# A change to a kernel

A Trainium2 kernel in raw Bass. Each change is traced through the code before it is run; then its result is given, and at the end why.

## The inputs

From the reference program:

~~~python
kernel_name = 'mk_gnn_resnorm_d2_gnn_r32_d7d7f8'
~~~

The reference program's inputs, by name, type and shape:

~~~text
x: float32 [3125, 256]
src: int32 [50000]
dst: int32 [50000]
L0_gnn_W0: float32 [256, 512]
L0_gnn_b0: float32 [256]
L0_gnn_W1: float32 [256, 512]
L0_gnn_b1: float32 [256]
L1_gnn_W_self: float32 [256, 256]
L1_gnn_W_neigh: float32 [256, 256]
~~~

## The kernel

This version passes the check below. Parts that the changes do not touch are left out, as marked.

~~~python
from contextlib import ExitStack
import concourse.bass as bass
from concourse import mybir
N, E, F = 3125, 50000, 256
P = 125
NT = N // P
CH = E // P
PARTS = ((0, 112), (112, P))
BOTH = 16 * len(PARTS)
SLAB = N + 3
G = 4
W = 25
# ... lines 13 to 20 left out
FILLS = len(SETS)
# ... lines 22 to 36 left out
NSC = 8
# ... lines 38 to 56 left out
def gnn(nc, x, src, dst, w0, b0, w1, b1, wself, wneigh, out):
    ctx = ExitStack()
    with ctx:
# ... lines 60 to 64 left out
        class Arena:
            def __init__(self, at, end):
                self.at, self.end = (at + 31) // 32 * 32, end
            def __call__(self, name, shape, dt):
# ... lines 69 to 71 left out
                t = nc.alloc_sbuf_tensor_at(name, shape, dt, offset=self.at)
                self.at += (size + 31) // 32 * 32
                assert self.at <= self.end, (name, self.at, self.end)
                return t
        keep = Arena((nc.sbuf_base + 31) // 32 * 32, nc.sbuf_usable_end)
        ct_at = keep.at
# ... lines 78 to 82 left out
        scales = keep("scales", [128, 2 * NSC], F32)
        unscale = keep("unscale", [128, 8], F32)
        rdeg = [keep(f"rdeg{l}", [P, NT], F32) for l in range(2)]
# ... lines 86 to 90 left out
        shared_at = keep.at
        bld = Arena(shared_at, nc.sbuf_usable_end)
        hots_at = bld.at
# ... lines 94 to 125 left out
        bound = held[5]("bound", [1, NSC], F32)
        bound2 = held[5]("bound2", [1, NSC], F32)
        svi = held[5]("svi", [1, 8], I32)
        sbits = held[5]("sbits", [1, 8], I32)
        srow = held[5]("srow", [1, 2 * NSC], F32)
# ... lines 131 to 147 left out
        before = pre("before", [EG, EQ, QN], F16)
# ... lines 149 to 175 left out
        own_in = [lay(f"own_in{i}", [P, F], F32) for i in range(2)]
        t2 = [lay(f"t2_{i}", [P, F], F32) for i in range(2)]
        part = [lay(f"part{i}", [128, 2 * F], F16) for i in range(2)]
        tr_sb = [lay(f"tr_sb{i}", [128, 4, 128], F16) for i in range(2)]
        own_st = lay("own_st", [P, F], F32)
        tree_at = lay.at
# ... lines 182 to 184 left out
        m8_at = lay.at
# ... lines 186 to 209 left out
        bank = [pair[i // 2][:, 4 * (i % 2):4 * (i % 2) + 4, :].rearrange("p w c -> p (w c)") for i in range(4)]
        bank += [ctx.enter_context(nc.psum_tensor(f"bank{i}", [128, 512], F32)) for i in range(4, 8)]
        tr16 = [bank[4 + i][:, :].bitcast(F16).rearrange("p (k c) -> p k c", c=128) for i in range(2)]
        xp = bank[7][:, 0:2 * P].rearrange("p (c n) -> p c n", c=2)
        agg, dense = bank[0:3], bank[3:5]
# ... lines 215 to 234 left out
        slab_ready, part_zeroed, eye_added, deg_summed = sem("slab_ready"), sem("part_zeroed"), sem("eye_added"), sem("deg_summed")
# ... lines 236 to 245 left out
        own_loaded, own_biased = [sem("own_loaded0"), sem("own_loaded1")], sem("own_biased")
        deg_split, deg_done, deg_ready = sem("deg_split"), sem("deg_done"), sem("deg_ready")
        agg_done, t2_ready = sem("agg_done"), sem("t2_ready")
        hi_ready, lo_ready = sem("hi_ready"), sem("lo_ready")
# ... lines 250 to 259 left out
        dve_step, act_step, pool_step = sem("dve_step"), sem("act_step"), sem("pool_step")
        def halves(i):
            if i < 2:
                out = w_parts[0][:, i].rearrange("p q (a f) -> p q a f", a=2)
                return out[:, 0], out[:, 1], w_t[1][:, i::2, :], scales[:, 4:5]
            at = (i - 2) * F
            out = w_parts[1][:, :, :, at:at + F]
            return out[:, :, 0, :], out[:, :, 1, :], (ws_nat, wn_nat)[i - 2][:, :, :], scales[:, 3 + i:4 + i]
# ... lines 268 to 271 left out
        def _(sp):
# ... lines 273 to 293 left out
            def store_own(t):
                sp.wait_ge(own_copied, t + 2)
                sp.dma_start(own_dram[t], own[:, t % 2, 0:F]).then_inc(own_stored[t % 2], 16)
            for t in range(NT - 1):
                for o in OWN[t]:
                    store_own(o)
                store_slab(t)
                if 3 < t < 6:
                    sp.wait_ge(w_split, 2 * t - 6)
                    sp.dma_start(wparts_dram[t - 4], w_parts[t - 4][:, :, :, :].rearrange("p h q f -> p (h q f)")
                                 ).then_inc(w_stored, 16)
            for o in OWN[NT - 1]:
                store_own(o)
            def load_w(l):
                sp.dma_start(w_lay[:, :, :, :].rearrange("p h q f -> p (h q f)"), wparts_dram[l]).then_inc(w_in[l], 16)
            def load_bias(l, b):
                sp.dma_start(bias_sb[:, :], b.rearrange("(o f) -> o f", o=1).broadcast_to([P, F])
                             ).then_inc(bias_loaded[l], 16)
            def load_own(l, T):
                k = l * NT + T
                if k > 1:
                    sp.wait_ge(t2_ready, k - 1)
                if l:
                    sp.wait_ge(own1_stored, 16 * T + 16)
                else:
                    sp.wait_ge(own_stored[T % 2], 16 * (T // 2 + 2))
                sp.dma_start(own_in[k % 2][:, :], (own_dram, own1_dram)[l][T]).then_inc(own_loaded[k % 2], 16)
            def turn(i):
                sp.wait_ge(y_ready if i >= NT else lo_ready, i % NT + 1)
                if i > 1:
                    sp.wait_ge(mm_done, i - 1)
                sp.dma_start_transpose(tr_sb[i % 2][:, :, :], part[i % 2][:, :]).then_inc(turned[i % 2], 16)
            def store_own1(T):
                sp.wait_ge(own1_copied, T + 1)
                sp.dma_start(own1_dram[T], own_st[:, :]).then_inc(own1_stored, 16)
            sp.wait_ge(tr_done, 4 * (NT - 1) + 1)
            load_own(0, 0)
            load_bias(0, b0)
            load_own(0, 1)
            store_slab(NT - 1)
            sp.wait_ge(w_stored, 32)
            sp.wait_ge(own_done, NT)
            load_w(0)
            for T in range(NT):
                if T + 2 < NT:
                    load_own(0, T + 2)
                turn(T)
                if T:
                    store_own1(T - 1)
            def load_x(T):
                if T > 1:
                    sp.wait_ge(x_read, T - 1)
                sp.dma_start(x_in[T % 2][:, :], x_t[T]).then_inc(x_in_loaded[T % 2], 16)
            def load_c(T):
                if T >= CR:
                    sp.wait_ge(c_loaded[T % CR], BOTH * (T // CR))
                for lo, hi in PARTS:
                    sp.dma_start(region[home(T)][lo:hi, 0:N], c_dram[T, lo:hi, :]).then_inc(c_loaded[T % CR], 16)
            def store_z(T):
                sp.wait_ge(z_copied, T + 1)
                sp.dma_start(z_dram[T], z_st[T % 2][:, :]).then_inc(z_stored[T % 2], 16)
            sp.wait_ge(slab_stored[0], BOTH * 13)
            sp.wait_ge(slab_stored[1], BOTH * 12)
            sp.wait_ge(deg_done, NT)
            load_x(0)
            load_x(1)
            sp.wait_ge(own_biased, NT)
            load_bias(1, b1)
            load_own(1, 0)
            load_own(1, 1)
            store_own1(NT - 1)
            sp.wait_ge(mm_done, NT)
            load_w(1)
            for T in range(NT):
                if T:
                    turn(NT + T - 1)
                    sp.wait_ge(agg_done, NT + T + 1)
                    load_c(T - 1)
                if T + 2 < NT:
                    load_own(1, T + 2)
                    load_x(T + 2)
                if T > 1:
                    store_z(T - 2)
            turn(2 * NT - 1)
            store_z(NT - 2)
            store_z(NT - 1)
            sp.wait_ge(z_stored[0], 16 * 13)
            sp.wait_ge(z_stored[1], 16 * 12)
            def load_z(g):
                sp.dma_start(zt[:, g * ZG:(g + 1) * ZG, :], z_dram[g * ZG:(g + 1) * ZG].rearrange("t p f -> p t f")
                             ).then_inc(z_loaded[g], 16)
            load_z(0)
            sp.wait_ge(sp_ready, NT)
            load_c(NT - 1)
            for g in range(1, NT // ZG):
# ... lines 389 to 394 left out
        def _(pool):
# ... lines 396 to 440 left out
            def step(ins):
                steps[0] += 1
                ins.then_inc(pool_step, 1)
                pool.wait_ge(pool_step, steps[0])
            def split_a0(t):
# ... lines 446 to 449 left out
                nc.gpsimd.tensor_tensor(xs[:, t, F:2 * F], a0, xs[:, t, 0:F], ALU.subtract).then_inc(a0_split, 1)
# ... lines 451 to 453 left out
            def add_bias(k):
                pool.wait_ge(own_loaded[k % 2], 16 * (k // 2 + 1))
                nc.gpsimd.tensor_tensor(own_in[k % 2][:, :], own_in[k % 2][:, :], bias_sb[:, :], ALU.add).then_inc(own_biased, 1)
            for done in tr_free:
                pool.wait_ge(done, 2 * NT + 1)
            pool.wait_ge(a0_split, NT + 2)
            for i, t in enumerate(part):
                nc.gpsimd.memset(t[96:128, :], 0.0).then_inc(part_zeroed, 1)
                pool.wait_ge(part_zeroed, i + 1)
            pool.wait_ge(bias_loaded[0], 16)
            nc.gpsimd.tensor_tensor(bias_sb[:, :], bias_sb[:, :], scales[0:P, 1:2].broadcast_to([P, F]), ALU.mult
# ... lines 465 to 468 left out
            def y_low(T):
                pool.wait_ge(y_high, T + 1)
                out = part[(NT + T) % 2][0:P, :]
                nc.gpsimd.tensor_tensor(out[:, F:2 * F], t2[(NT + T) % 2][:, :], out[:, 0:F], ALU.subtract).then_inc(y_ready, 1)
            def sp_low(T):
                pool.wait_ge(sp_high, T + 1)
                nc.gpsimd.tensor_tensor(xs[:, T, F:2 * F], work[T % 2][:, :], xs[:, T, 0:F], ALU.subtract).then_inc(sp_ready, 1)
# ... lines 476 to 487 left out
        def _(dve):
            done = [0]
            def step(ins):
                done[0] += 1
                ins.then_inc(dve_step, 1)
                dve.wait_ge(dve_step, done[0])
            v = nc.vector
            def whole_part(out, given, size, step):
                step(v.tensor_scalar(out, given, 1.0 / size, 0.5 / size - 0.5, ALU.mult, ALU.add))
                step(v.tensor_scalar(out, out, ROUND, -ROUND, ALU.add, ALU.add))
            def noted(ins):
                done[0] += 1
                ins.then_inc(dve_step, 1)
                return done[0]
# ... lines 502 to 510 left out
            step(v.tensor_scalar(rest[:, :], edges_f[:, 1], 1.0 / QW, 0.5 / QW - 0.5, ALU.mult, ALU.add))
            step(v.tensor_scalar(quint[:, 0:EW], rest[:, :], ROUND, -ROUND, ALU.add, ALU.add))
            v.scalar_tensor_tensor(rest[:, :], quint[:, 0:EW], -float(QW), edges_f[:, 1], ALU.mult, ALU.add).then_inc(pieces_in, 1)
            dve.wait_ge(floats_ready, 2)
            whole_part(block_no[:, :], edges_f[:, 0], P, step)
            v.scalar_tensor_tensor(row_no[:, :], block_no[:, :], -float(P), edges_f[:, 0], ALU.mult, ALU.add).then_inc(pieces_in, 1)
            dve.wait_ge(pieces_in, 2)
            v.scalar_tensor_tensor(slot_no[:, :], block_no[:, :], float(QW), rest[:, :], ALU.mult, ALU.add).then_inc(pieces_in, 1)
# ... lines 519 to 522 left out
            def unpack(k):
                lo, hi = PICKS[k]
                dve.wait_ge(row_copied, k + 1)
                step(v.scalar_tensor_tensor(held_row[:, :, lo:hi], row[:, :, lo:hi], float(PACK * PACK - PACK), row[:, :, lo:hi],
                                            ALU.is_lt, ALU.mult))
                step(v.tensor_tensor(fold[:, lo:hi], held_row[:, 0, lo:hi], held_row[:, 1, lo:hi], ALU.add))
                step(v.tensor_scalar(row_key[:, lo:hi], fold[:, lo:hi], 1.0 / PACK, -0.49, ALU.mult, ALU.add))
                v.tensor_scalar(row_key[:, lo:hi], row_key[:, lo:hi], ROUND, -ROUND, ALU.add, ALU.add).then_inc(cols_ready, 1)
                dve.wait_ge(cols_ready, 2 * k + 1)
                v.scalar_tensor_tensor(row_src[:, lo:hi], row_key[:, lo:hi], -float(PACK), fold[:, lo:hi],
                                       ALU.mult, ALU.add).then_inc(cols_ready, 1)
# ... lines 534 to 551 left out
            for l in range(2):
                for h in range(2):
                    at = 6 + 2 * l + h
                    v.tensor_reduce(stat[:, at:at + 1], w_nat[:, l, h, :], X, ALU.add, apply_absolute_value=True).then_inc(w_sums, 1)
# ... lines 556 to 574 left out
            def general_table():
                count = [0]
                def step(ins):
                    count[0] += 1
                    ins.then_inc(slow_step, 1)
                    dve.wait_ge(slow_step, count[0])
# ... lines 581 to 585 left out
                step(v.scalar_tensor_tensor(key[:, :, :], hi_f[:, 1], float(NT * W - W), by_chunk[1], ALU.mult, ALU.add))
                step(v.scalar_tensor_tensor(srcp[:, :, :], hi_f[:, 0], -float(P), by_chunk[0], ALU.mult, ALU.add))
                step(v.scalar_tensor_tensor(key[:, :, :], hi_f[:, 0], float(W), key[:, :, :], ALU.mult, ALU.add))
# ... lines 589 to 591 left out
                for j in range(2):
                    for g in range(EQ):
                        last = v.tensor_scalar(wdiag[:, j, g, :], identf[0:EG, 0:EG], wlim[:, j, g:g + 1], None, ALU.mult)
# ... lines 595 to 603 left out
                step(v.scalar_tensor_tensor(cover2[:, :], bank[3][0:P, 0:CH], wcol[:, :], cover[:, :], ALU.is_ge, ALU.mult))
                step(v.tensor_tensor(cover3[:, :], cover2[:, :], rev_f[:, :], ALU.mult))
                step(v.tensor_tensor(cover4[:, :], cover2[:, :], inc_f[:, :], ALU.mult))
                step(v.tensor_reduce(lim[:, 0:1], cover3[:, :], X, ALU.max))
                step(v.tensor_reduce(lim[:, 1:2], cover4[:, :], X, ALU.max))
                step(v.tensor_scalar(lim[:, 2:3], lim[:, 0:1], -1.0, float(CH), ALU.mult, ALU.add))
                step(v.tensor_tensor(lim[:, 3:4], lim[:, 1:2], lim[:, 2:3], ALU.subtract))
                step(v.tensor_scalar(lim[:, 4:5], lim[:, 3:4], 1.0 / G, (G - 1.0) / G + 0.5 / G - 0.5, ALU.mult, ALU.add))
# ... lines 612 to 618 left out
                step(v.tensor_tensor_scan(rows[:, 1, 1:NW + 1], rows[:, 3, 0:NW], rows[:, 2, 0:NW], 0.0, ALU.mult, ALU.add))
# ... lines 620 to 638 left out
            def bounds():
                count = [0]
                def step(ins):
                    count[0] += 1
                    ins.then_inc(bound_step, 1)
                    dve.wait_ge(bound_step, count[0])
                dve.wait_ge(stat_row, 1)
                step(v.tensor_copy(sv[:, :, :], bank[6][0:1, 0:2 * NST].rearrange("p (a b) -> p a b", a=2)))
                step(v.tensor_scalar(sv[:, 0, 0:3].bitcast(I32), sv[:, 0, 0:3].bitcast(I32), 0.5, float((127 << 22) + (16 << 23)),
                                     ALU.mult, ALU.add))
                step(v.tensor_tensor(bound[:, :], sv[:, 0, 0::2], sv[:, 0, 1::2], ALU.max))
                step(v.tensor_tensor(bound[:, 0:1], bound[:, 0:1], bound[:, 1:2], ALU.max))
                step(v.scalar_tensor_tensor(bound[:, 1:2], bound[:, 0:1], bound[:, 3:4], bound[:, 7:8], ALU.mult, ALU.add))
                step(v.tensor_tensor(bound[:, 7:8], bound[:, 1:2], bound[:, 4:5], ALU.mult))
                step(v.tensor_tensor(sparse_sum[:, :], sv[:, 1, 12:13], sv[:, 1, 13:14], ALU.add))
                step(v.tensor_scalar(bound[:, 2:3], sparse_sum[:, :], 1.01 * F ** 0.5, None, ALU.mult))
                step(v.tensor_scalar(bound[:, 5:6], bound[:, 5:6], 1.0, None, ALU.add))
                step(v.tensor_scalar(bound2[:, :], bound[:, :], 1e-13, None, ALU.max))
                step(v.tensor_scalar(svi[:, 0:NSC], bound2[:, :].bitcast(I32), 0x7F800000, None, ALU.bitwise_and))
                step(v.tensor_scalar(sbits[:, 0:NSC], svi[:, 0:NSC], -1.0, float(268 << 23), ALU.mult, ALU.add))
                step(v.tensor_copy(srow[:, 0:NSC], sbits[:, 0:NSC].bitcast(F32)))
                v.tensor_scalar(srow[:, NSC:2 * NSC], svi[:, 0:NSC].bitcast(F32), 2.0 ** -14, None, ALU.mult).then_inc(scale_row, 1)
            def scales_out():
                dve.wait_ge(scale_psum, 1)
                v.tensor_copy(scales[:, :], bank[6][:, 32:32 + 2 * NSC]).then_inc(scale_ready, 1)
                dve.wait_ge(scale_ready, 1)
                v.tensor_tensor(unscale[:, 0:2], scales[:, NSC:NSC + 2], scales[:, NSC + 3:NSC + 5], ALU.mult
                                ).then_inc(unscale_ready, 1)
                v.tensor_scalar(unscale[:, 2:4], scales[:, NSC + 5:NSC + 7], 1.0 / YS, None, ALU.mult
                                ).then_inc(unscale_ready, 1)
                dve.wait_ge(unscale_ready, 2)
                v.tensor_tensor(unscale[:, 4:6], unscale[:, 0:2], scales[:, 1:NSC:6], ALU.mult).then_inc(unscale_ready, 1)
                v.tensor_tensor(unscale[:, 6:7], unscale[:, 3:4], scales[:, 2:3], ALU.mult).then_inc(unscale_ready, 1)
            def w_low(i):
                dve.wait_ge(w_hi, i + 1)
                hi, lo, w, by = halves(i)
                v.scalar_tensor_tensor(lo, w, by, hi, ALU.mult, ALU.subtract).then_inc(w_split, 1)
            def tr_copy(t, g):
                dve.wait_ge(tr_done, 4 * t + g + 1)
                v.tensor_copy(ct[:, TG0[g]:TG0[g] + TG[g], t, :], tr16[1][0:P, 0:TG[g], 0:PC]).then_inc(tr_free[1], 1)
            def general_hots(w):
                first = dve.value_load(table[0:1, 0, ds(w, 1)], min_val=0, max_val=CH)
                g0 = dve.value_load(table[0:1, 1, ds(w, 1)], min_val=0, max_val=NW * CH)
                g1 = dve.value_load(table[0:1, 1, ds(w + 1, 1)], min_val=0, max_val=NW * CH)
                off = woff[:, ds(w, 1)]
                with dve.Fori(g0, g1) as j:
                    chunk = nc.s_assert_within((j - g0) * G + first, 0, CH,
                                               skip_runtime_bounds_check_because="groups cover whole chunks up to the padding")
                    for k in range(G):
                        dve.wait_ge(jobs_done, j * G + k + 1)
                        v.tensor_scalar(src_hot[k][:, 0:P], iota16[0:P, 0:P], srcp_t[:, ds(chunk + k, 1)], None,
                                        ALU.is_equal)
                        v.tensor_scalar(key_hot[k][:, :], iota16[0:P, :], off, key_t[:, ds(chunk + k, 1)], ALU.add,
                                        ALU.is_equal).then_inc(hot_ready, 1)
            def sum_tree(T):
                count = [8 * T]
                def step(ins):
                    count[0] += 1
                    ins.then_inc(tree_step, 1)
                    dve.wait_ge(tree_step, count[0])
                quint = [region[T][:, 5 * PC * k:5 * PC * (k + 1)] for k in range(5)]
                step(v.tensor_tensor(tree[:, :], quint[0], quint[1], ALU.add))
                for k in range(2, 5):
                    step(v.tensor_tensor(tree[:, :], tree[:, :], quint[k], ALU.add))
                step(v.tensor_tensor(tree2[:, :], tree[:, 0:2 * PC], tree[:, 2 * PC:4 * PC], ALU.add))
                step(v.tensor_tensor(tree2[:, 0:PC], tree2[:, 0:PC], tree[:, 4 * PC:5 * PC], ALU.add))
                step(v.tensor_tensor(tree2[:, 0:PC], tree2[:, 0:PC], tree2[:, PC:2 * PC], ALU.add))
                if T > 1:
# ... lines 707 to 717 stand in the diff
                for t in range(1, NT):
                    more = t + 1 < NT
                    if more:
                        quick_hots(t + 1, 0)
                    if t == 1:
                        largest_x(3)
                    if t == 2:
                        dve.wait_ge(cols_copied, 4)
                        bound_rows()
                    tr_copy(t - 1, 1)
                    if 3 < t < 6:
                        w_low(2 * t - 8)
                    if more:
                        quick_hots(t + 1, 1)
                    if t == 1:
                        largest_w()
                    if t == 3:
                        scales_out()
                    if 3 < t < 6:
                        w_low(2 * t - 7)
                    if more:
                        quick_hots(t + 1, 2)
                    if t == 2:
                        bounds()
                    if more:
                        quick_hots(t + 1, 3)
# ... lines 744 to 750 stand in the diff
                largest_x(3)
                largest_w()
                bound_rows()
                bounds()
                scales_out()
                for u in range(WT):
                    general_hots(u)
                for i in range(4):
                    w_low(i)
                with dve.Fori(1, NT) as t:
                    for u in range(WT):
# ... lines 762 to 802 stand in the diff
            step(v.tensor_scalar(rdeg_dst[:, :], rdeg_dst[:, :], 1.0, None, ALU.max))
            step(v.reciprocal(rdeg_dst[:, :], rdeg_dst[:, :]))
            step(v.tensor_scalar(rdeg_dst[:, :], rdeg_dst[:, :], scales[0:P, NSC + 2:NSC + 3], None, ALU.mult))
            def largest(T, r):
                b = T % 2
                if r == 0:
                    dve.wait_ge(hn_ready, T + 1)
                    if T > 1:
                        dve.wait_ge(sp_ready, T - 1)
                else:
                    dve.wait_ge(dve_step, replaced[T])
                found[T] = noted(v.max(m8[b][:, :], (work if r else hn)[b][:, :]))
            def replace(T, r):
                b = T % 2
                dve.wait_ge(dve_step, found[T])
                replaced[T] = noted(v.match_replace(work[b][:, :], m8[b][:, :], (work if r else hn)[b][:, :], NEG))
            def keep_largest(T):
                b = T % 2
                dve.wait_ge(dve_step, replaced[T])
                v.scalar_tensor_tensor(work[b][:, :], work[b][:, :], NEG, hn[b][:, :], ALU.is_equal, ALU.mult
                                       ).then_inc(sparse_ready, 1)
            found, replaced = {}, {}
            for T in range(NT):
                b, K = T % 2, T - 3
                t = t2[(NT + T) % 2]
                half = first_half(1, T)
                if K >= 0:
                    largest(K, 0)
                dve.wait_ge(dve_step, half)
                second_half(1, T)
                if K >= 0:
                    replace(K, 0)
                dve.wait_ge(x_in_loaded[b], 16 * (T // 2 + 1))
                dve.wait_ge(t2_ready, NT + T + 1)
                v.scalar_tensor_tensor(t[:, :], t[:, :], 0.0, x_in[b][:, :], ALU.max, ALU.add).then_inc(x_read, 1)
                if K >= 0:
                    largest(K, 1)
                dve.wait_ge(x_read, T + 1)
                stats = noted(v.bn_stats(st6[b][:, :], t[:, :]))
                if K >= 0:
                    replace(K, 1)
                dve.wait_ge(dve_step, stats)
                v.bn_aggr(mv[b][:, :], st6[b][:, :]).then_inc(var_ready, 1)
                if K >= 0:
# ... lines 847 to 850 left out
                root = noted(v.reciprocal(sd[b][:, 1:2], sd[b][:, 0:1]))
                if K >= 0:
                    replace(K, 3)
                dve.wait_ge(dve_step, root)
                v.tensor_scalar(t[:, :], t[:, :], mv[b][:, 0:1], sd[b][:, 1:2], ALU.subtract, ALU.mult).then_inc(normed, 1)
# ... lines 856 to 862 left out
            for T in range(NT):
# ... lines 864 to 866 left out
                step(v.scalar_tensor_tensor(z, ps[0:P, 0:F], rdeg_dst[:, T:T + 1], z, ALU.mult, ALU.add))
                v.scalar_tensor_tensor(z, ps[0:P, F:2 * F], rdeg_dst[:, T:T + 1], z, ALU.mult, ALU.add).then_inc(n3_read, 1)
# ... lines 869 to 872 left out
                step(v.reciprocal(sd[b][:, 1:2], sd[b][:, 0:1]))
                v.tensor_scalar(z, z, mv[b][:, 0:1], sd[b][:, 1:2], ALU.subtract, ALU.mult).then_inc(o_ready, 1)
        @block.scalar
        def _(act):
# ... lines 877 to 964 left out
            def own_copy(t, par, m):
# ... lines 966 to 968 left out
                a.activation(own[:, par, :], bank[6][0:P, :], ACT.Copy, scale=scales[0:P, 1:2]).then_inc(own_copied, 1)
# ... lines 970 to 1014 left out
                    w_high(i)
                for m0, m1 in ((0, HELD // 2), (HELD // 2, NT // 2)):
                    if m0:
                        act.wait_ge(w_stored, 32)
                    with act.Fori(m0, m1) as m:
                        t = m * 2 + 1
                        for par, tt in ((1, t), (0, t + 1)):
                            for u in range(WT):
                                win_copy(tt, par, u)
                                if u < 4:
                                    tr_copy(tt - 1, u)
                                if u == 1:
                                    own_t(tt - 1)
                                if u == 4:
                                    own_copy(tt - 1, 1 - par, m)
                for g in range(4):
                    tr_copy(NT - 1, g)
            act.wait_ge(matched_ready, 1)
            total = act.value_load(matched[0:1, 0:1], min_val=0, max_val=E)
            with act.If(total > E - 1):
                quick_copies()
            with act.If(total < E):
                square_x(2)
                act.wait_ge(win_read, FILLS - 1)
                act.wait_ge(table_ready, 1)
                copies()
                own_t(NT - 1)
                own_copy(NT - 1, 0, NT // 2)
            def part_free(i):
                if i > 1:
                    act.wait_ge(turned[i % 2], 16 * (i // 2))
            def h_high(T):
                act.wait_ge(t2_ready, T + 1)
                part_free(T)
                a.activation(part[T % 2][0:P, 0:F], t2[T % 2][:, :], ACT.Relu).then_inc(hi_ready, 1)
            def own1_out(T):
                act.wait_ge(mm_done, T + 1)
                if T:
                    act.wait_ge(own1_stored, 16 * T)
                ps = dense[T % 2]
                a.activation(own_st[:, :], ps[0:P, 0:F], ACT.Copy, scale=unscale[0:P, 1:2]).then_inc(own1_copied, 1)
                a.activation(a1[:, T, 0:F], ps[0:P, F:2 * F], ACT.Copy, scale=unscale[0:P, 5:6]).then_inc(a1_hi, 1)
            def degree(T, k):
                lo, hi = DG[k]
# ... lines 1059 to 1064 stand in the diff
            act.wait_ge(own_stored[1], 16 * 13)
            act.wait_ge(a0_split, NT + 2)
            act.wait_ge(own_done, NT)
            for free in tr_free:
                act.wait_ge(free, 2 * NT + 1)
            for k in range(len(DG)):
                degree(0, k)
# ... lines 1072 to 1080 stand in the diff
                if T:
# ... lines 1082 to 1089 stand in the diff
                ps = dense[(NT + T) % 2]
                if T > 1:
                    act.wait_ge(sparse_ready, T - 1)
                a.activation(hn[T % 2][:, :], ps[0:P, F:2 * F], ACT.Copy, scale=unscale[0:P, 6:7]).then_inc(hn_ready, 1)
                if T > 1:
                    act.wait_ge(z_stored[T % 2], 16 * (T // 2))
                a.activation(z_st[T % 2][:, :], ps[0:P, 0:F], ACT.Copy, scale=unscale[0:P, 2:3]).then_inc(z_copied, 1)
            def root(T):
                act.wait_ge(var_ready, T + 1)
                a.activation(sd[T % 2][:, 0:1], mv[T % 2][:, 1:2], ACT.Sqrt, bias=epsy[:, :], scale=1.0 / YS ** 2
                             ).then_inc(sd_ready, 1)
            def y_high_part(T):
                act.wait_ge(normed, T + 1)
                part_free(NT + T)
                a.activation(part[(NT + T) % 2][0:P, 0:F], t2[(NT + T) % 2][:, :], ACT.Copy).then_inc(y_high, 1)
            def sp_high_part(T):
                act.wait_ge(sparse_ready, T + 1)
                a.activation(xs[:, T, 0:F], work[T % 2][:, :], ACT.Copy).then_inc(sp_high, 1)
            for T in range(NT):
                if T > 1:
                    dense_out(T - 2)
                root(T)
                y_high_part(T)
                if T > 2:
                    sp_high_part(T - 3)
            dense_out(NT - 2)
            sp_high_part(NT - 3)
            dense_out(NT - 1)
            sp_high_part(NT - 2)
            sp_high_part(NT - 1)
            for T in range(NT):
                act.wait_ge(var3, T + 1)
                a.activation(sd[T % 2][:, 0:1], mv[T % 2][:, 1:2], ACT.Sqrt, bias=epsb[:, :]).then_inc(sd3, 1)
        @block.tensor
        def _(pe):
            mm = nc.tensor.matmul
            def keep_clock(b, n):
                for _i in range(n):
                    mm(b[:, :], warm[:, 0:128], warm[:, 128:640], start=True, stop=True, skip_group_check=True)
            pe.wait_ge(warm_ready, 1)
            keep_clock(bank[3], 14)
            for g in range(EQ):
                pe.wait_ge(before_ready, g + 1)
                for out, lo, hi in ((bank[0], 0, 4 * P), (bank[1], 4 * P, QN)):
# ... lines 1134 to 1150 left out
            for k, (lo, hi) in enumerate(PICKS):
                for blk in range(2):
                    out = both[1][:, blk, 0:hi - lo] if k else bank[4][:, blk * hi:(blk + 1) * hi]
                    mm(out, ones_row[:, :], minus_row[:, lo:hi], start=True, stop=False, skip_group_check=True)
                    for g in range(EQ):
# ... lines 1156 to 1158 left out
                        at = (g + blk) * P
                        for n, m in enumerate((quint, piece[:, 0], piece[:, 1])):
                            last = mm(out, m[:, at:at + 128], pick[:, g, lo:hi],
# ... lines 1162 to 1167 left out
            def fill(t, f):
# ... lines 1169 to 1172 left out
                if n >= 2:
                    t2, f2 = divmod(n - 2, FILLS)
                    if f2 == FILLS - 1:
                        pe.wait_ge(slab_ready, t2 + 1)
                    else:
                        pe.wait_ge(win_read, (FILLS - 1) * t2 + f2 + 1)
# ... lines 1179 to 1220 left out
            def scales_b():
                pe.wait_ge(scale_row, 1)
                mm(bank[6][:, 32:32 + 2 * NSC], onesf[:, :], srow[:, :], start=True, stop=True).then_inc(scale_psum, 1)
# ... lines 1224 to 1292 left out
                    par = (t - 1) % 2
                    own = OWN[t]
                    fill(t, 0)
                    if t == 2:
                        bounds_t()
                    if t in KEEP:
                        keep_clock(bank[7], KEEP[t])
                    if own:
                        own_product(own[0], 0)
                    transposes(t - 1, par, 0)
                    fill(t, 1)
                    if t == 3:
                        scales_b()
                    if t in KEEP:
                        keep_clock(bank[7], KEEP[t])
                    if own:
                        own_product(own[0], 1)
                    transposes(t - 1, par, 1)
                    if own and own[0] + 1 < NT:
                        own_transposes(own[0] + 1, xs32[:, own[0] + 1, :])
                    fill(t, 2)
                    if t == 2:
                        bounds_row()
                    if t in KEEP:
                        keep_clock(bank[7], KEEP[t])
                    transposes(t - 1, par, 2)
                    if len(own) > 1:
                        own_product(own[1], 0)
                    fill(t, 3)
                    if t in KEEP:
                        keep_clock(bank[7], KEEP[t])
                    if len(own) > 1:
                        own_product(own[1], 1)
                        if own[1] + 1 < NT:
                            own_transposes(own[1] + 1, xs32[:, own[1] + 1, :])
                    transposes(t - 1, par, 3)
                    if t == 3:
                        own_transposes(0, xs32[:, 0, :])
                for g in range(4):
                    transposes(NT - 1, 0, g)
            def block_of(T, t):
                return region[T][:, t * PC:t * PC + (128 if t < NT - 1 else P)]
            def aggregate(l, T, t0, t1):
# ... lines 1336 to 1341 stand in the diff
                             skip_group_check=True)
                if t1 == NT:
                    ins.then_inc(agg_done, 1)
            def product(i):
                pe.wait_ge(turned[i % 2], 16 * (i // 2 + 1))
                if 1 < i < NT + 2:
                    pe.wait_ge(a1_lo, i - 1)
                elif i > 1:
                    pe.wait_ge(z_copied, i - NT - 1)
                    pe.wait_ge(hn_ready, i - NT - 1)
                pe.wait_ge(w_in[i // NT], 16)
                in_parts(dense[i % 2][:, :], lambda k: tr_sb[i % 2][:, k, :], w_lay).then_inc(mm_done, 1)
            def degrees(T):
                pe.wait_ge(deg_split, T + 1)
                if T:
                    pe.wait_ge(deg_ready, T)
                mm(bank[7][0:P, T:T + 1], deg16[T % 2][:, 0, 0:P], ones16[:, :], start=True, stop=False, skip_group_check=True)
                mm(bank[7][0:P, T:T + 1], deg16[T % 2][:, 1, 0:P], ones16[:, :], start=False, stop=True, skip_group_check=True
                   ).then_inc(deg_done, 1)
            def layer_start():
                pe.wait_ge(a0_split, NT)
                for free in tr_free:
                    pe.wait_ge(free, 2 * (NT - 1) + 1)
                aggregate(0, 0, 0, NT - 2)
                aggregate(0, 1, 0, 9)
                for free in tr_free:
                    pe.wait_ge(free, 2 * NT + 1)
                pe.wait_ge(a0_split, NT + 2)
                aggregate(0, 0, NT - 2, NT)
# ... lines 1371 to 1377 stand in the diff
                layer_start()
            with pe.If(total < E):
                pe.wait_ge(win_read, FILLS - 1)
                general_table()
                bounds_t()
                bounds_row()
                scales_b()
                windows()
                transposes(NT - 1, 0, 0)
                own_transposes(NT - 1, xs32[:, NT - 1, :])
                transposes(NT - 1, 0, 1)
                transposes(NT - 1, 0, 2)
                transposes(NT - 1, 0, 3)
# ... lines 1391 to 1412 stand in the diff
            aggregate(1, 0, 20, NT - 2)
            aggregate(1, 1, 0, 14)
            pe.wait_ge(a1_lo, NT)
            aggregate(1, 0, NT - 2, NT)
            aggregate(1, 1, 14, NT)
            for T in range(2, NT):
                aggregate(1, T, 0, NT)
                product(NT + T - 2)
            def last_sum(T, b0_, b1_):
                if b0_ == 0:
                    pe.wait_ge(c_loaded[T % CR], BOTH * (T // CR + 1))
                    if T >= 8:
                        pe.wait_ge(n3_read, T - 7)
                for b in range(b0_, b1_):
                    lhs = region[home(T)][:, b * P:b * P + (128 if b < NT - 1 else P)]
                    ins = mm(out3[T % 8][0:lhs.shape[1], :], lhs, xs[:, b, :], start=b == 0, stop=b == NT - 1,
                             skip_group_check=True)
                if b1_ == NT:
                    ins.then_inc(n3_done, 1)
            pe.wait_ge(sp_ready, 20)
            pe.wait_ge(deg_ready, NT)
            pe.wait_ge(t2_ready, 2 * NT - 2)
            last_sum(0, 0, 20)
            last_sum(1, 0, 8)
            product(2 * NT - 2)
            last_sum(1, 8, 20)
            pe.wait_ge(t2_ready, 2 * NT)
            last_sum(2, 0, 8)
            product(2 * NT - 1)
            last_sum(2, 8, 20)
            last_sum(3, 0, 20)
            last_sum(4, 0, 20)
            last_sum(5, 0, 20)
            for b in range(20, NT):
                pe.wait_ge(sp_ready, b + 1)
                if b < NT - 1:
                    last_sum(0, b, b + 1)
            for T in range(6):
                last_sum(T, NT - 1 if T == 0 else 20, NT)
            pe.wait_ge(z_copied, NT)
            pe.wait_ge(hn_ready, NT)
            for T in range(6, NT):
                last_sum(T, 0, NT)
# ... lines 1456 to 1471 left out
~~~

## The check

Each version is built for the chip and then run in the instruction-level simulator with its race detector on. The run must end, and the outputs must be finite and agree with the reference within bounds. A version can fail by a data race, a semaphore race, a deadlock, NaN or inf, wrong values, a read of memory that it has not written, or a refusal by the build. The simulator fills memory that was never written with NaN and refuses most reads of bytes that still belong to an earlier tile. The race detector takes semaphore waits and drains, with what follows from them, as order. Queue order serves between TensorE's matmuls and transposes, except in the row-tile case below; on another engine it does not order a compute instruction's write after an earlier compute instruction's read, whatever the distance. It also counts as data races, when nothing orders them, two engines on one PSUM bank and 32-partition quadrant, reads included; two matmuls from different row tiles of one tiling mode into one bank and quadrant; and two Pool instructions in which different Q7 cores both read or both write the same 16 partitions, the cores being counted from each operand's start partition. A wait on an engine's compute instruction covers its earlier compute instructions. Most reads of SBUF or PSUM bytes last written under another tensor's name are refused, padding included.

## Change 1, to the kernel above

~~~diff
--- before.py
+++ after.py
@@ -707,11 +707,37 @@
                     dve.wait_ge(deg_done, T - 1)
                 step(v.tensor_copy(deg16[T % 2][:, 0, :], tree2[:, 0:PC]))
                 v.tensor_tensor(deg16[T % 2][:, 1, :], tree2[:, 0:PC], deg16[T % 2][:, 0, :], ALU.subtract).then_inc(deg_split, 1)
-            def first_trees():
+            def invert(T):
+                dve.wait_ge(deg_done, T + 1)
+                step(v.tensor_scalar(rdeg[0][:, T:T + 1], bank[7][0:P, T:T + 1], 1.0, None, ALU.max))
+                step(v.reciprocal(rdeg[0][:, T:T + 1], rdeg[0][:, T:T + 1]))
+                v.tensor_scalar(rdeg[1][:, T:T + 1], rdeg[0][:, T:T + 1], scales[0:P, NSC + 7:NSC + 8], None, ALU.mult
+                                ).then_inc(deg_ready, 1)
+            def first_half(l, T):
+                k = l * NT + T
+                dve.wait_ge(own_biased, k + 1)
+                dve.wait_ge(deg_ready, T + 1)
+                dve.wait_ge(agg_done, k + 1)
+                return noted(v.scalar_tensor_tensor(t2[k % 2][:, :], agg[k % 3][0:P, 0:F], rdeg[l][:, T:T + 1],
+                                                      own_in[k % 2][:, :], ALU.mult, ALU.add))
+            def second_half(l, T):
+                k = l * NT + T
+                v.scalar_tensor_tensor(t2[k % 2][:, :], agg[k % 3][0:P, F:2 * F], rdeg[l][:, T:T + 1], t2[k % 2][:, :],
+                                       ALU.mult, ALU.add).then_inc(t2_ready, 1)
+            def low_half(T):
+                dve.wait_ge(hi_ready, T + 1)
+                v.scalar_tensor_tensor(part[T % 2][0:P, F:2 * F], t2[T % 2][:, :], 0.0, part[T % 2][0:P, 0:F],
+                                       ALU.max, ALU.subtract).then_inc(lo_ready, 1)
+            def layer_begin():
                 for free in tr_free:
                     dve.wait_ge(free, 2 * NT + 1)
                 sum_tree(0)
                 sum_tree(1)
+                invert(0)
+                dve.wait_ge(dve_step, first_half(0, 0))
+                second_half(0, 0)
+                low_half(0)
+            ahead = done[0]
             dve.wait_ge(matched_ready, 1)
             total = dve.value_load(matched[0:1, 0:1], min_val=0, max_val=E)
             with dve.If(total > E - 1):
@@ -744,7 +770,8 @@
                     tr_copy(t - 1, 3)
                 for g in (1, 3):
                     tr_copy(NT - 1, g)
-                first_trees()
+                layer_begin()
+            done[0] = ahead
             with dve.If(total < E):
                 general_table()
                 clear_tr()
@@ -762,41 +789,23 @@
                         general_hots(t * WT + u)
                         if u == 1:
                             v.tensor_copy(xstage[:, :], xs32[:, ds(t - 1, 1), :].rearrange("p o f -> p (o f)")).then_inc(own_staged, 1)
-                first_trees()
-            def invert(T):
-                dve.wait_ge(deg_done, T + 1)
-                step(v.tensor_scalar(rdeg[0][:, T:T + 1], bank[7][0:P, T:T + 1], 1.0, None, ALU.max))
-                step(v.reciprocal(rdeg[0][:, T:T + 1], rdeg[0][:, T:T + 1]))
-                v.tensor_scalar(rdeg[1][:, T:T + 1], rdeg[0][:, T:T + 1], scales[0:P, NSC + 7:NSC + 8], None, ALU.mult
-                                ).then_inc(deg_ready, 1)
-            def first_half(l, T):
-                k = l * NT + T
-                dve.wait_ge(own_biased, k + 1)
-                dve.wait_ge(deg_ready, T + 1)
-                dve.wait_ge(agg_done, k + 1)
-                return noted(v.scalar_tensor_tensor(t2[k % 2][:, :], agg[k % 3][0:P, 0:F], rdeg[l][:, T:T + 1],
-                                                      own_in[k % 2][:, :], ALU.mult, ALU.add))
-            def second_half(l, T):
-                k = l * NT + T
-                v.scalar_tensor_tensor(t2[k % 2][:, :], agg[k % 3][0:P, F:2 * F], rdeg[l][:, T:T + 1], t2[k % 2][:, :],
-                                       ALU.mult, ALU.add).then_inc(t2_ready, 1)
+                layer_begin()
             def a1_low(T):
                 dve.wait_ge(a1_hi, T + 1)
                 v.scalar_tensor_tensor(a1[:, T, F:2 * F], dense[T % 2][0:P, F:2 * F], unscale[0:P, 5:6], a1[:, T, 0:F],
                                        ALU.mult, ALU.subtract).then_inc(a1_lo, 1)
-            invert(0)
             for T in range(NT):
-                dve.wait_ge(dve_step, first_half(0, T))
-                second_half(0, T)
-                dve.wait_ge(hi_ready, T + 1)
-                v.scalar_tensor_tensor(part[T % 2][0:P, F:2 * F], t2[T % 2][:, :], 0.0, part[T % 2][0:P, 0:F],
-                                       ALU.max, ALU.subtract).then_inc(lo_ready, 1)
+                if T:
+                    dve.wait_ge(dve_step, first_half(0, T))
+                    second_half(0, T)
+                    low_half(T)
+                if 0 < T < NT - 1:
+                    sum_tree(T + 1)
                 if T + 1 < NT:
                     invert(T + 1)
-                if T + 2 < NT:
-                    sum_tree(T + 2)
-                if T:
-                    a1_low(T - 1)
+                if T > 1:
+                    a1_low(T - 2)
+            a1_low(NT - 2)
             a1_low(NT - 1)
             dve.wait_ge(deg_summed, NT * len(DG))
             step(v.tensor_reduce(rdeg_dst[:, :], deg_part[:, :, :], X, ALU.add))
@@ -1059,6 +1068,8 @@
                 if T or k:
                     act.wait_ge(deg_summed, len(DG) * T + k)
                 a.activation(unread[:, 0:(hi - lo) * P].rearrange("p (b s) -> p b s", s=P), ct[:, lo:hi, T, 0:P], ACT.Copy, accum_out=deg_part[:, T, k:k + 1]).then_inc(deg_summed, 1)
+            act.wait_ge(part_zeroed, 2)
+            h_high(0)
             act.wait_ge(slab_stored[0], BOTH * 13)
             act.wait_ge(slab_stored[1], BOTH * 12)
             act.wait_ge(own_stored[0], 16 * 14)
@@ -1072,9 +1083,6 @@
             for T in range(NT):
                 if T + 1 < NT:
                     degree(T + 1, 0)
-                if T == 0:
-                    act.wait_ge(part_zeroed, 2)
-                    h_high(0)
                 if T + 1 < NT:
                     degree(T + 1, 1)
                     degree(T + 1, 2)
@@ -1082,8 +1090,9 @@
                     h_high(T)
                 if T == NT - 2:
                     act.wait_ge(deg_summed, NT * len(DG))
-                if T:
-                    own1_out(T - 1)
+                if T > 1:
+                    own1_out(T - 2)
+            own1_out(NT - 2)
             own1_out(NT - 1)
             def dense_out(T):
                 act.wait_ge(mm_done, NT + T + 1)
@@ -1336,6 +1345,8 @@
                 k = l * NT + T
                 if t0 == 0 and k > 2:
                     pe.wait_ge(t2_ready, k - 2)
+                if t0 == t1:
+                    return
                 for t in range(t0, t1):
                     lhs = block_of(T, t)
                     ins = mm(agg[k % 3][0:lhs.shape[1], :], lhs, parts[l][:, t, :], start=t == 0, stop=t == NT - 1,
@@ -1371,7 +1382,7 @@
                 degrees(0)
                 aggregate(0, 1, 9, NT)
                 degrees(1)
-                aggregate(0, 2, 0, 9)
+                aggregate(0, 2, 0, NT)
             total = pe.value_load(matched[0:1, 0:1], min_val=0, max_val=E)
             with pe.If(total > E - 1):
                 fills()
@@ -1391,22 +1402,20 @@
                 own_product(NT - 1, 0)
                 own_product(NT - 1, 1)
                 layer_start()
-            aggregate(0, 2, 9, 20)
+            product(0)
+            aggregate(0, 3, 0, 14)
             degrees(2)
-            aggregate(0, 2, 20, NT)
-            product(0)
-            aggregate(0, 3, 0, 8)
             product(1)
-            aggregate(0, 3, 8, 17)
-            degrees(3)
-            aggregate(0, 3, 17, NT)
-            product(2)
-            degrees(4)
+            aggregate(0, 3, 14, NT)
             for T in range(4, NT):
-                aggregate(0, T, 0, NT)
-                if T + 1 < NT:
-                    degrees(T + 1)
-                product(T - 1)
+                at = max(0, 16 - T)
+                aggregate(0, T, 0, at)
+                product(T - 2)
+                aggregate(0, T, at, 16)
+                degrees(T - 1)
+                aggregate(0, T, 16, NT)
+            degrees(NT - 1)
+            product(NT - 2)
             pe.wait_ge(a1_lo, NT - 2)
             aggregate(1, 0, 0, 20)
             product(NT - 1)
~~~

### Trace

1. The diff, hunk by hunk.
 - DVE: `invert`, `first_half`, `second_half` move up. `low_half` is new, holding the old inline `part` write. `first_trees` becomes `layer_begin`, which also runs invert(0), both halves of tile 0 and low_half(0). `ahead = done[0]` is saved.
 - DVE: both branches end in `layer_begin()`, with `done[0] = ahead` between them.
 - DVE main loop: tile 0's work is skipped, `sum_tree(T + 1)` precedes `invert(T + 1)`, and `a1_low` lags by two, with a1_low(NT-2) and a1_low(NT-1) at the end.
 - ACT: `h_high(0)` and its `part_zeroed` wait move before the `slab_stored` waits. `own1_out` lags by two.
 - PE: `aggregate` returns on an empty range. `layer_start` does all of aggregate(0, 2). The layer-0 loop has a new order of aggregate, product and degrees on banks 0-2, 3-4 and 7.

2. Step counts on `dve_step`. Does the count agree after either branch? `layer_begin` makes two `step` calls in `invert` and one `noted` in `first_half`, so three. The reset makes both branches start from `ahead`, and both end at `ahead + 3`. `bounds`, `general_table` and `sum_tree` shadow `step` with their own semaphores. `sum_tree` makes 7 + 1 = 8 steps per tile, matching `count = [8 * T]`, and tiles still run 0, 1, 2, ... in order. The counts hold.

3. DVE order at the start. Before the change it was trees 0 and 1, invert(0), first_half(0, 0), second_half, then the `hi_ready` wait and the low part. The new order is the same, only inside the branch. `deg_done` >= 1 comes from `degrees(0)` in `layer_start`, which needs `deg_split` >= 1 from sum_tree(0). `agg_done` >= 1 comes from aggregate(0, 0, NT-2, NT), also there. Nothing in `layer_start` waits for tile 0's `t2_ready`, since the wait needs k > 2.

4. ACT's early `h_high(0)`. Could its write of part[0][0:P, 0:F] hit bytes still being stored by the slab or own DMAs? The removed protection was `slab_stored`, `own_stored`, `a0_split`, `own_done` and `tr_free`. The Pool `memset(t[96:128, :], 0.0)` already writes the same columns of `part` in partitions 96 to 127 after only `tr_free` and `a0_split`. A 125-partition source stored from those columns would already race with it. ACT waits for `part_zeroed` >= 2 behind that memset, and for `t2_ready` >= 1. As for progress, t2_ready = 1 needs Pool's bias work, SP's loads, PE and DVE, none of which is shown waiting on ACT's later `degree`. No fault shows here.

5. Banks. `degrees(T)` writes bank 7 after `deg_ready` >= T, and `invert(T)` reads it after `deg_done` >= T + 1, so the two alternate. `product(i)` reuses dense[i % 2] after `a1_lo` >= i - 1, meaning a1_low(i-2) is done, and that waits for `a1_hi` >= i - 1, which follows both ACT reads in `own1_out(i - 2)`. Since the Trainium skill's PSUM page counts any two engines on a bank and quadrant as a collision, this chain matters, and it is intact.

6. Empty range. At T = 16, `at` = 0: aggregate(0, 16, 0, 0) waits for `t2_ready` >= 14 and returns, then aggregate(0, 16, 0, 16) starts with `start=t == 0`. At T = 4, `at` = 12 and the pieces are 0-12, 12-16, 16-25. Each tile gives one `agg_done`.

7. PE order in layer 0, run by hand: degrees(0), degrees(1), aggregate(0, 2), product(0), aggregate(0, 3, 0, 14), degrees(2), product(1), aggregate(0, 3, 14, 25). Then at T = 4: aggregate(0, 4, 0, 12), product(2), aggregate(0, 4, 12, 16), degrees(3), aggregate(0, 4, 16, 25). Reaching product(2), PE has given three `deg_done` increments.

8. DVE loop by hand.
 - T = 0: invert(1) waits `deg_done` >= 2, given by degrees(1).
 - T = 1: first_half(0, 1) needs `agg_done` >= 2; low_half(1); sum_tree(2) waits `deg_done` >= 1; invert(2) waits `deg_done` >= 3, given by degrees(2), whose own waits are `deg_split` >= 3 and `deg_ready` >= 2. No a1_low, because `if T > 1` is false.
 - T = 2: first_half(0, 2) needs `agg_done` >= 3; low_half(2); sum_tree(3) waits `deg_done` >= 2; then invert(3), whose first line `dve.wait_ge(deg_done, T + 1)` asks for 4. Only after it comes a1_low(0).

9. Does PE give the fourth `deg_done` without a1_low(0)? It comes from degrees(3), behind product(2) in PE's stream. `product(2)` meets `if 1 < i < NT + 2: pe.wait_ge(a1_lo, i - 1)`, so it needs `a1_lo` >= 1. The only first increment is a1_low(0), which sits behind invert(3) on DVE. PE therefore waits on DVE's a1_low(0), and DVE waits on PE's degrees(3). Could another instruction feed `deg_done`? Each `degrees` adds one and SP's `deg_done, NT` matches 25 tiles, so no. Could `a1_lo` already be 1? DVE has passed no a1_low in T = 0 or T = 1, so it stands at 0.

10. The old order for contrast: DVE ran a1_low(0) at T = 1, after invert(2) only, and PE ran degrees(3) before product(2). The change moved both the wrong way: a1_low one trip later, degrees behind the product.

11. ACT cannot break the cycle. own1_out(0) at T = 2 supplies `a1_hi` = 1, but DVE has not reached the instruction that uses it. SP's turn(2) is satisfied by `lo_ready` = 3 and does not help either.

12. Weighing. Steps 4 and 5 leave no race in the printed lines before this point. The wait cycle of step 9 depends on no timing and is common to both branches, since the loops follow the Ifs. The run should stop with PE at product(2) on `a1_lo` and DVE at invert(3) on `deg_done`, a deadlock.

Verdict before the run: it deadlocks (chance of passing: 2 in 100).

### Result

The version deadlocked.

~~~text
DeadlockException: Deadlock detected!
simulate(): machine quiescent with 21 timeline(s) still parked — deadlock:
  core 0 I-10736: parked on SemWait { wait: SyncWait { sync_type: semaphore, id: 200, ant_name: Some("a1_lo"), wait_mode: sem_ge_imm, wait_value: Some(1), wait_reg: None }, receive_overhead_ns: 12 }
  core 0 I-1102: parked on SemWait { wait: SyncWait { sync_type: semaphore, id: 185, ant_name: Some("own_loaded1"), wait_mode: sem_ge_imm, wait_value: Some(48), wait_reg: None }, receive_overhead_ns: 35 }
  core 0 I-3043: parked on SemWait { wait: SyncWait { sync_type: semaphore, id: 188, ant_name: Some("deg_done"), wait_mode: sem_ge_imm, wait_value: Some(4), wait_reg: None }, receive_overhead_ns: 7 }
[cut]
~~~

## Trying a fix

Step 9 found this wait cycle. The message's `a1_lo` parked at 1 is PE at product(2), and `deg_done` parked at 4 is DVE at invert(3). The repair must issue a1_low(0) before invert(3); reordering DVE keeps PE's new order. The remaining entries are cut.

~~~diff
--- before.py
+++ after.py
@@ -802,8 +802,8 @@
                 if 0 < T < NT - 1:
                     sum_tree(T + 1)
+                if T > 1:
+                    a1_low(T - 2)
                 if T + 1 < NT:
                     invert(T + 1)
-                if T > 1:
-                    a1_low(T - 2)
             a1_low(NT - 2)
             a1_low(NT - 1)
~~~

At T = 2, a1_low(0) needs only own1_out(0), which follows h_high(2) and product(0). It then frees product(2), degrees(3) and invert(3), and later trips repeat that order. Step counts stay equal. The remaining risk is a race: turn(0) no longer follows ACT's `slab_stored` waits through `hi_ready`, and the layout around `tr_sb` is left out. A pass is likely. Chance of passing: 83 in 100.

The patched version passed the check.

The pass confirms that the cycle was the one fault the check stopped on; the patched version was not run on a chip. It cures the fault: `a1_low` keeps its two-trip lag and PE its new order, but `invert(T + 1)` now stands behind `a1_low(T - 2)`. "The repair must issue a1_low(0) before invert(3)" is too strong: issuing `degrees(3)` before `product(2)` on PE would also break the cycle. "The remaining entries are cut" skips one that is printed: `own_loaded1` at 48 is Pool's `add_bias(5)`, which waits for SP's `load_own(0, 5)` and is held up behind the cycle, not part of it. The forecast's `tr_sb` risk rested on left-out layout.

## Why change 1 failed

Each engine meets its waits in program order. An increment that stands behind an unmet wait cannot serve another engine, and here each side's increment stood behind the wait that needed the other's. This rule comes from the code.

A chip would hang too (not run); the Trainium skill's page on debugging hangs lists unsatisfiable semaphore waits as a cause.

The trace in hindsight. The trace's forecast was right, by the real cause. Step 9 decided it, with step 7 supplying the count of three `deg_done` and step 8 the wait for 4.

One small false phrase: step 10, "after invert(2) only". In the old T = 1 trip `sum_tree(3)` also stood before `a1_low(0)`; it asked for `deg_done` >= 2, already given, so the contrast holds.

Step 4 on the early `h_high(0)` leaned on left-out layouts and on an inference from the Pool memset. Step 2's equal count after both branches leaned on left-out lines of helpers that the branches call. The failing run settles neither, but both changes remain in the patched version, which passed the check.

To carry over. When work is reordered or delayed on several engines in a software pipeline, list for each engine the waits that stand ahead of each increment, in a middle trip and in the first and last trips. Then check that no increment sits behind a wait that needs it through another engine, and repeat this for every engine after moving one call.
